# A change to a kernel

A Trainium2 kernel in raw Bass. Each change is traced through the code before it is run; then its result is given, and at the end why.

## The inputs

From the reference program:

~~~python
kernel_name = 'mk_cond_seq_d2_seqx_r4_7f09a1'
~~~

The reference program's inputs, by name, type and shape:

~~~text
x: float32 [4, 512, 256]
cond_2048: float32 [4, 512]
mask_BxS_ff1: float32 [4, 512]
L0_cond_pos: float32 [512, 1, 32]
L0_cond_rms_w: float32 [256]
L0_cond_w_cond: float32 [512, 512]
L0_cond_w_qkv: float32 [256, 768]
L0_cond_w_out: float32 [256, 256]
L1_cond_norm_w: float32 [256]
L1_cond_norm_b: float32 [256]
L1_cond_q_w: float32 [256, 256]
L1_cond_q_b: float32 [256]
L1_cond_k_w: float32 [256, 256]
L1_cond_k_b: float32 [256]
L1_cond_v_w: float32 [256, 256]
L1_cond_v_b: float32 [256]
L1_cond_emb_w: float32 [512, 512]
L1_cond_emb_b: float32 [512]
L1_cond_sb_norm_w: float32 [256]
L1_cond_sb_norm_b: float32 [256]
L1_cond_out_w: float32 [256, 256]
L1_cond_out_b: float32 [256]
~~~

## The kernel

This version passes the check below. Parts that the changes do not touch are left out, as marked.

~~~python
from contextlib import ExitStack
import concourse.bass as bass
from concourse import mybir
F32 = mybir.dt.float32
F16 = mybir.dt.float16
BF16 = mybir.dt.bfloat16
ALU = mybir.AluOpType
ACT = mybir.ActivationFunctionType
AX = mybir.AxisListType
P = 128
B, S, C, H = 4, 512, 256, 16
DH = C // H
HALF = DH // 2
TPB = S // P
NT = B * TPB
CT = C // P
COND = 2 * C
KC = COND // P
G = 4
NG = H // G
KT = TPB
W = DH + 1
W32 = 32
# ... lines 24 to 31 stand in the diff
NA, ND = 4, 3
SLOTS = 4
SHIFTS = 3
VALUES = 3
# ... lines 36 to 42 stand in the diff
def spread(pieces):
    table = {}
    for step, by_tile in pieces.items():
        for k, names in enumerate(by_tile):
            table[step, k] = names
    return table
def turn(kind, b):
    return ("turn", kind, b, 0), ("turn", kind, b, 1)
def qk(layer, b, *chunks):
    return tuple(("qk", layer, b, i) for i in chunks)
def v(layer, b):
# ... lines 54 to 71 stand in the diff
    _other = v(0, 3)[1:] if _b == 0 else v(1, _b - 1)[1:]
    PIECES[_s] = (turn("f0", _b), (), *one(y(0, _b)))
    PIECES[_s + 1] = (_other, (), (), ())
    PIECES[_s + 2] = (turn("p1", _b), qk(1, _b, 0), qk(1, _b, 1), qk(1, _b, 2))
    PIECES[_s + 3] = (qk(1, _b, 3), (), v(1, _b)[:1], ())
PIECES[20] = (qk(1, LAST, 3), (), v(1, LAST)[:1], v(1, LAST)[1:])
PIECES[22] = (*one(turn("f1", 0)), (), ())
PIECES[23] = ((), (), y(1, 0)[:1], ())
PIECES[24] = ((), (), (), y(1, 0)[1:])
PIECES[26] = (*one(turn("f1", 1)), (), ())
PIECES[27] = ((), (), y(1, 1)[:1], ())
PIECES[28] = ((), (), (), y(1, 1)[1:])
PIECES[30] = (*one(turn("f1", 2)), (), ())
PIECES[31] = ((), *one(y(1, 2)), ())
STATISTICS = {}
for _b in range(B):
    STATISTICS[5 + NG * _b, 3] = ("p1", _b, 0)
    STATISTICS[6 + NG * _b, 0] = ("p1", _b, 1)
for _b in range(B - 1):
# ... lines 91 to 147 stand in the diff
MAXED = [h for op, h in KEY_TILE if op == "max"]
def scored(s, k):
    return A["score", s, k, SCORED[-1]] + 1
def maxed(s):
    return D["max", s, KT - 1, MAXED[-1]] + 1
def turned(use):
    return A[("turn",) + use + (CT - 1,)] + 1
def await_read(engine, q, use):
    kind, b = USES[use]
    layer = int(kind[1])
    if kind[0] == "p":
        engine.wait_ge(q.a_made, max(A["v", layer, b, 1], A["qk", layer, b, 3]) + 1)
    else:
        engine.wait_ge(q.d_made, D["y", layer, b, 1] + 1)
def await_shift(engine, q, n):
    if n in POOL_SHIFTS:
        engine.wait_ge(q.pool_shift, POOL_SHIFTS.index(n) + 1)
    else:
        engine.wait_ge(q.shift_made, dve_shifts(n))
def dve_shifts(n):
    return n + 1 - len([i for i in POOL_SHIFTS if i <= n])
# ... lines 169 to 182 left out
def build(nc, x, condT, mask, tables, vecs, w_cond, w_qkv, w_out, w_qkv1, v_b, emb_w, out_w, out_b, out):
# ... lines 184 to 187 left out
    with ExitStack() as ctx:
        def sb(name, shape, dt=F32):
            return ctx.enter_context(nc.sbuf_tensor(name, shape, dt))
        bank = [ctx.enter_context(nc.psum_tensor(f"bank{i}", [P, 512], F32))[:, :] for i in range(8)]
        m.a_banks, m.d_banks, m.ACC = bank[0:NA], bank[NA:NA + ND], bank[NA + ND]
        m.X = sb("X", [P, NT, C])
        m.O = [sb(f"O{i}", [P, TPB, C]) for i in range(2)]
        m.XN = [sb(f"XN{i}", [P, TPB, C]) for i in range(2)]
# ... lines 196 to 201 left out
        m.kx = sb("kx", [P, B, 512], F16)
        m.kx0 = sb("kx0", [P, P], F16)
        m.idle = sb("idle", [P, 512], F16)
        m.shift = [sb(f"shift{i}", [P, 2, 512], F16) for i in range(SHIFTS)]
# ... lines 206 to 220 left out
        m.condT = sb("condT", [P, KC, B])
        m.es = sb("es", [P, KC, B])
# ... lines 223 to 231 left out
        m.moments = {kind: sb(f"moments_{kind}", [P, NT, 2]) for kind in ("p0", "p1", "f1")}
        m.last_stats = sb("last_stats", [P, TPB, 2, 6])
# ... lines 234 to 237 left out
        m.rstd = {kind: sb(f"rstd_{kind}", [P, NT]) for kind in ("p0", "p1", "f1")}
# ... lines 239 to 242 left out
        m.roped = [[sb(f"roped{e}{i}", [P, 512]) for i in range(2)] for e in range(2)]
        m.parts = sb("parts", [P, 2, 4, 512], F16)
# ... lines 245 to 250 left out
        q.a_made = sem("a_made")
        q.a_done = sem("a_done")
        q.d_made = sem("d_made")
        q.d_done = sem("d_done")
# ... lines 255 to 261 left out
        q.xn_made = sem("xn_made")
# ... lines 263 to 266 left out
        q.rope_dve = sem("rope_dve")
# ... lines 268 to 278 left out
        q.rstd0_made = sem("rstd0_made")
# ... lines 280 to 282 left out
        q.es_step = sem("es_step")
# ... lines 284 to 288 left out
        q.units_made = sem("units_made")
        q.high_made = sem("high_made")
# ... lines 291 to 295 left out
        q.last_step = sem("last_step")
# ... lines 297 to 305 left out
        q.cond_in = sem("cond_in")
        q.vecs_in = sem("vecs_in")
        q.wc_in = sem("wc_in")
        q.w0_in = sem("w0_in")
        q.w1_in = sem("w1_in")
        q.emb_in = sem("emb_in")
# ... lines 312 to 343 left out
def tensor(nc, pe, m, q):
# ... lines 345 to 348 left out
    def d_free(place):
        if place >= ND:
            pe.wait_ge(q.d_done, place - ND + 1)
        return d_bank(m, place)
    def score(s, k, h):
        slot, keys = s % SLOTS, slice(k * P, (k + 1) * P)
        i, rows = half(h)
        bank = a_free(A["score", s, k, h])
        nc.tensor.matmul(bank, m.k_s[slot][rows, i, keys], m.q_s[slot][rows, i, :], start=True, stop=False)
    def shift(s, k, h):
        layer, b = s // (B * NG), s // NG % B
        i, rows = half(h)
        if k == 0 and h == SCORED[0]:
            pe.wait_ge(q.shift_in[s % SHIFTS], 32 * (s // SHIFTS + 1))
            pe.wait_ge(q.units_made, 6)
            if layer and b == 0:
                pe.wait_ge(q.mask_rows, 64)
        keys = m.kx[rows, b, k * P:(k + 1) * P] if layer else m.kx0[rows, :]
        nc.tensor.matmul(a_bank(m, A["score", s, k, h]), keys, m.shift[s % SHIFTS][rows, i, :],
                         start=False, stop=True).then_inc(q.a_made, 1)
    def row_score(n, k, h):
        slot, queries = n % SLOTS, slice(k * P, (k + 1) * P)
        i, rows = half(h)
        if k == 0 and h == MAXED[0]:
            pe.wait_ge(q.operands_in[slot], 32 * (n // SLOTS + 1))
        bank = d_free(D["max", n, k, h])
        nc.tensor.matmul(bank, m.q_s[slot][rows, i, queries], m.k_s[slot][rows, i, :],
                         start=True, stop=True).then_inc(q.d_made, 1)
    def values(s, k):
        pu, g = divmod(s, NG)
        if k == 0:
# ... lines 380 to 386 left out
            elif g == 0:
                pe.wait_ge(q.v_made, KT * (pu - B + 1))
# ... lines 389 to 394 left out
    def turn_shift(n):
        bank = a_free(A["shift", n]).bitcast(F16)
        await_shift(pe, q, n)
        nc.tensor.transpose(bank[0:G * 2 * KT, 0:P], m.neg_max[n % 2][:, :, :, :, :].rearrange("p a l i q -> p (a l i q)"),
                            m.ident16[:, :]).then_inc(q.a_made, 1)
    def turn_output(s):
        bank = d_free(D["output", s])
        pe.wait_ge(q.acc_copied, s + 1)
        for t in range(KT):
            last = nc.tensor.transpose(bank[:, t * P:(t + 1) * P], m.oT[:, t * P:(t + 1) * P], m.ident[:, :])
        last.then_inc(q.d_made, 1)
    def turn_tokens(piece):
        _, kind, b, h = piece
        bank = a_free(A[piece])
        if kind == "f0":
            pe.wait_ge(q.d_done, D["output", NG * b + NG - 1] + 1)
            src = m.O[b % 2]
        else:
# ... lines 413 to 419 left out
            elif h == 0:
                pe.wait_ge(q.xn_made, TPB * n)
# ... lines 422 to 424 left out
    def queries_keys(piece):
        _, layer, b, i = piece
        use = USES.index((("p0", "p1")[layer], b))
        bank = a_free(A[piece])
        if i == 0:
            pe.wait_ge((q.w0_in, q.w1_in)[layer], 16)
            pe.wait_ge(q.a_done, turned(USES[use]))
        for k in range(CT):
            last = nc.tensor.matmul(bank, m.wqkv[layer][:, k, i * P:(i + 1) * P], m.xT[use % 2][:, k, :],
                                    start=(k == 0), stop=(k == CT - 1))
        last.then_inc(q.a_made, 1)
    def token_values(piece):
        _, layer, b, j = piece
        use = USES.index((("p0", "p1")[layer], b))
        bank = a_free(A[piece])
        for t in range(2):
            at = slice((2 * j + t) * P, (2 * j + t + 1) * P)
            for k in range(CT):
                last = nc.tensor.matmul(bank[:, t * C:(t + 1) * C], m.xT[use % 2][:, k, at],
                                        m.wqkv[layer][:, k, 2 * C:3 * C], start=(k == 0), stop=(k == CT - 1))
        last.then_inc(q.a_made, 1)
    def tokens_out(piece):
        _, layer, b, j = piece
        use = USES.index((("f0", "f1")[layer], b))
        bank = d_free(D[piece])
        if j == 0:
            pe.wait_ge(q.late_in, 64)
            if layer:
                pe.wait_ge(q.silu_made, CT * (b + 1))
            else:
                pe.wait_ge(q.a_done, turned(USES[use]))
        for t in range(2):
            at = slice((2 * j + t) * P, (2 * j + t + 1) * P)
            for k in range(CT):
                last = nc.tensor.matmul(bank[:, t * C:(t + 1) * C], m.xT[use % 2][:, k, at], m.wo[layer][:, k, :],
                                        start=(k == 0), stop=(k == CT - 1))
        last.then_inc(q.d_made, 1)
    def conditioning(piece, vector, chunks):
        bank = d_free(D[piece])
        for c in chunks:
            for k in range(KC):
                last = nc.tensor.matmul(bank[:, c * B:(c + 1) * B], m.wc[:, k, c * P:(c + 1) * P], vector[:, k, :],
                                        start=(k == 0), stop=(k == KC - 1))
        last.then_inc(q.d_made, 1)
    def keep_busy(count, bank):
        for _ in range(count):
            nc.tensor.matmul(bank, m.idle[:, 0:P], m.idle[:, :], start=True, stop=True)
    def last_batch():
        values(GROUPS - 1, KT - 1)
        pe.wait_ge(q.d_done, len(D))
        for p in range(PAIRS):
            pe.wait_ge(q.last_copied, p + 1)
            for t in pair(p):
                last = nc.tensor.transpose(m.d_banks[p][:, t % 2 * P:(t % 2 + 1) * P], m.oT[:, t * P:(t + 1) * P],
                                               m.ident[:, :])
            last.then_inc(q.last_turned, 1)
        keep_busy(LAST_BUSY[0], m.d_banks[2])
        for p in range(PAIRS):
            for t in pair(p):
                pe.wait_ge(q.last_normal, t + 1)
                for h in range(CT):
                    last = nc.tensor.transpose(m.a_banks[CT * p + h][:, t % 2 * P:(t % 2 + 1) * P],
                                               last_normal(m)[:, t, h * P:(h + 1) * P], m.ident[:, :])
            last.then_inc(q.last_tokens, 1)
        keep_busy(LAST_BUSY[1], m.d_banks[2])
        for p in range(PAIRS):
            pe.wait_ge(q.last_silu, CT * (p + 1))
            for t in pair(p):
                for k in range(CT):
                    last = nc.tensor.matmul(sum_bank(m, t)[:, 0:C],
                                            last_tokens(m)[:, k, t * P:(t + 1) * P], m.wo[1][:, k, :],
# ... lines 496 to 538 stand in the diff
        act.wait_ge(q.a_made, place + 1)
        return a_bank(m, place)
    def exponential(s, k, h):
        bank = made(A["score", s, k, h])
        if s and h == SCORED[0]:
            act.wait_ge(q.values_done, KT * (s - 1) + k + 1)
        act.activation(m.probs[k][:, h, :], bank, ACT.Exp, scale=1.0 if s >= B * NG else float(DH) ** -0.5)\
            .then_inc(q.a_done, 1)
    def copy_output(s):
        act.wait_ge(q.values_done, KT * (s + 1))
        if s:
            act.wait_ge(q.d_made, D["output", s - 1] + 1)
        act.activation(m.oT[:, :], m.ACC, ACT.Copy).then_inc(q.acc_copied, 1)
    def copy_shift(n):
        bank = made(A["shift", n]).bitcast(F16)
        if n >= 2:
            act.wait_ge(q.shift_in[(n - 2) % SHIFTS], 32 * ((n - 2) // SHIFTS + 1))
        act.activation(m.shift_rows[n % 2][:, :], bank[0:G * 2 * KT, 0:P], ACT.Copy).then_inc(q.a_done, 1)
    def tokens(piece):
        _, kind, b, h = piece
        use = USES.index((kind, b))
# ... lines 560 to 562 left out
        bank = made(A[piece])
        if kind == "p0":
            act.wait_ge(q.d_done, D["modulate",] + 1)
# ... lines 566 to 568 left out
        if kind == "f0":
            act.activation(to, bank, ACT.Copy).then_inc(q.a_done, 1)
        if kind == "p1":
            act.activation(to, bank, ACT.Identity, bias=m.vecs[:, NORM_B + h:NORM_B + h + 1],
                           scale=m.vecs[:, NORM_W + h:NORM_W + h + 1]).then_inc(q.a_done, 1)
        if kind == "f1":
# ... lines 575 to 578 left out
            scale, bias = m.mod1[:, 0, h, b:b + 1], m.mod1[:, 1, h, b:b + 1]
            act.activation(m.halved[h], bank, ACT.Identity, bias=bias, scale=scale).then_inc(q.halved_made, 1)
            act.activation(m.tanh[h], bank, ACT.Tanh, bias=bias, scale=scale).then_inc(q.a_done, 1)
    def queries_keys(piece):
        _, layer, b, i = piece
        pu, side = B * layer + b, i // 2
        bank = made(A[piece])
        if pu == 2:
            act.wait_ge(q.rope_dve, 6 * (side + 1))
        if pu >= 3:
            act.wait_ge(q.part_pool, 4 * (pu - 3) + 2 * (side + 1))
        if layer:
            at = (K_B if side else Q_B) + i % 2
            act.activation(m.plain[pu % 2][side][:, i % 2, :], bank, ACT.Identity, bias=m.vecs[:, at:at + 1])\
                .then_inc(q.a_done, 1)
        else:
            act.activation(m.plain[pu % 2][side][:, i % 2, :], bank, ACT.Copy).then_inc(q.a_done, 1)
    def token_values(piece):
        _, layer, b, j = piece
        pu = B * layer + b
        bank = made(A[piece])
        if layer:
            if b and j == 0:
                act.wait_ge(q.v_made, KT * b)
            for t in range(2):
                at = MASK + TPB * b + 2 * j + t
                act.activation(m.v_tmp[:, 2 * j + t, :], bank[:, t * C:(t + 1) * C], ACT.Copy,
                               scale=m.vecs[:, at:at + 1]).then_inc((q.v_half, q.a_done)[t], 1)
        else:
            if pu >= VALUES:
                act.wait_ge(q.values_done, KT * NG * (pu - VALUES + 1))
            act.activation(m.v_aug[pu % VALUES][:, 2 * j:2 * j + 2, :, 0:DH].rearrange("p t h d -> p (t h) d"),
                           bank.rearrange("p (n d) -> p n d", d=DH), ACT.Copy).then_inc(q.a_done, 1)
    def last_batch():
        act.wait_ge(q.values_done, KT * GROUPS)
        act.wait_ge(q.d_made, D["output", GROUPS - 2] + 1)
        for p in range(PAIRS):
            act.activation(m.oT[:, columns(p)], m.ACC[:, columns(p)], ACT.Copy).then_inc(q.last_copied, 1)
        act.wait_ge(q.silu_made, CT * LAST)
        for p in range(PAIRS):
            act.wait_ge(q.last_tokens, p + 1)
            for h in range(CT):
                act.activation(m.tanh[h][:, columns(p)], m.a_banks[CT * p + h][:, 0:2 * P], ACT.Tanh,
                               bias=m.mod1[:, 1, h, LAST:B], scale=m.mod1[:, 0, h, LAST:B]).then_inc(q.last_tanh, 1)
    act.dma_start(m.wc[:, :, :], m.in_wc).then_inc(q.wc_in, 16)
    act.wait_ge(q.cond_in, 16)
    act.activation(m.es[:, :, :], m.condT[:, :, :], ACT.Tanh, scale=0.5).then_inc(q.es_step, 1)
# ... lines 626 to 655 stand in the diff
        return engine.tensor_scalar(to[:, t, :], src[:, t, :], m.rstd[kind][:, at:at + 1], None, ALU.mult)
    return engine.tensor_scalar(to[:, t, :], src[:, t, :], m.moments[kind][:, at, 0:1], m.rstd[kind][:, at:at + 1],
                                ALU.subtract, ALU.mult)
def vector(dve, m, q):
    count = [0]
    def stat(ins):
        ins.then_inc(q.stat_step, 1)
# ... lines 663 to 666 left out
    def maximum(n, k, h):
        bank = made(D["max", n, k, h])
        if k == 0 and n >= 2:
            await_shift(dve, q, n - 2)
        to = m.row_max[n % 2][:, h % 2, h // 2, k:k + 1]
        layer, b = n // (B * NG), n // NG % B
        if layer:
            if b == 0:
                dve.wait_ge(q.mask_step, 1)
            dve.tensor_tensor_reduce(m.masked[D["max", n, k, h] % ND][:, :], bank, m.mask_bias[:, b, :], 1.0, LOWEST, ALU.add, ALU.max, to)\
               .then_inc(q.d_done, 1)
        else:
            dve.tensor_reduce(to, bank, AX.X, ALU.max).then_inc(q.d_done, 1)
    def negate(n):
        dve.wait_ge(q.d_done, maxed(n))
        if n >= 2:
            dve.wait_ge(q.a_made, A["shift", n - 2] + 1)
        high, low = m.neg_max[n % 2][:, :, 0, :, :], m.neg_max[n % 2][:, :, 1, :, :]
        row_max = m.row_max[n % 2][:, :, :, :]
        dve.tensor_scalar(high, row_max, -1.0 / UNIT, None, ALU.mult).then_inc(q.shift_high, 1)
# ... lines 687 to 689 left out
    def write_output(s):
        pu, g = divmod(s, NG)
        bank = made(D["output", s]).rearrange("p (t h w) -> p t h w", t=KT, h=G)
        if g == 0 and 2 <= pu < B + 2:
            dve.wait_ge(q.a_made, turned(("f0", pu - 2)))
        if g == 0 and pu >= B + 2:
            dve.wait_ge(q.xn_made, TPB * NORMAL.index(("f1", pu - 2 - B)))
        if s:
            dve.wait_ge(q.d_done, D["output", s - 1] + 1)
        dve.reciprocal(m.inv_sum[:, :, :, :], bank[:, :, :, DH:DH + 1]).then_inc(q.inv_made, 1)
        dve.wait_ge(q.inv_made, s + 1)
        dve.tensor_tensor(m.O[pu % 2][:, :, g * G * DH:(g + 1) * G * DH].rearrange("p t (h d) -> p t h d", d=DH),
                          bank[:, :, :, 0:DH], m.inv_sum[:, :, :, :].broadcast_to([P, KT, G, DH]), ALU.mult)\
           .then_inc(q.d_done, 1)
    def statistics(kind, b, src, t0, tiles):
# ... lines 705 to 710 left out
    def residual(piece):
        _, layer, b, j = piece
        bank = made(D[piece])
        t = TPB * b + 2 * j
        to = m.X[:, t:t + 2, :]
        if layer:
            dve.wait_ge(q.bias_added, b + 1)
        else:
            dve.wait_ge(q.xn_made, TPB * max(b, 1))
        dve.tensor_tensor(to, bank.rearrange("p (t c) -> p t c", c=C), to, ALU.add).then_inc(q.d_done, 1)
    def take_statistics(kind, b, j):
        if kind == "p1":
            dve.wait_ge(q.d_done, D["y", 0, b, j] + 1)
            statistics(kind, b, lambda t: m.X[:, TPB * b + t, :], 2 * j, 2)
        else:
            dve.wait_ge(q.d_done, D["output", NG * (B + b) + NG - 1] + 1)
            statistics(kind, b, lambda t: m.O[b % 2][:, t, :], 0, TPB)
        if j != 0:
            aggregate(kind, b)
    def opening():
        dve.memset(m.idle[:, :], 0.0).then_inc(q.idle_made, 1)
        dve.memset(m.ACC, 0.0).then_inc(q.acc_zero, 1)
        for t in (m.kx0[:, :], m.kx[:, :, :]):
            dve.memset(t, 0.0).then_inc(q.units_made, 1)
        token_statistics(0, 0, 1)
        dve.wait_ge(q.rstd0_made, 1)
        for t in range(TPB):
# ... lines 738 to 755 stand in the diff
            dve.wait_ge(q.x_in[b], 16)
            for t in range(TPB * b, TPB * b + TPB):
                dve.bn_stats(m.stats[:, t, :], m.X[:, t, :]).then_inc(q.p0_moments, 1)
        dve.wait_ge(q.p0_moments, t0 + t1)
        for t in range(t0, t1):
            dve.bn_aggr(m.moments["p0"][:, t, :], m.stats[:, t, :]).then_inc(q.p0_moments, 1)
        dve.wait_ge(q.p0_moments, 2 * t1)
        mean, var = m.moments["p0"][:, t0:t1, 0], m.moments["p0"][:, t0:t1, 1]
        dve.tensor_tensor(m.spread[:, t0:t1], mean, mean, ALU.mult).then_inc(q.p0_spread, 1)
        dve.wait_ge(q.p0_spread, 2 * n + 1)
        dve.scalar_tensor_tensor(m.spread[:, t0:t1], var, 1e-6, m.spread[:, t0:t1], ALU.add, ALU.add)\
           .then_inc(q.p0_spread, 1)
    def rope_begin(i):
        side, two = divmod(i, 2)
        x, z = m.roped[0][i % 2], m.roped[1][i % 2]
        dve.wait_ge(q.a_done, A["qk", 0, 0, 2 * side + 1] + 1)
        if i >= 2:
            dve.wait_ge(q.part_dve, i - 1)
        dve.tensor_tensor(x[:, :], m.plain[0][side][:, two, :], m.cos[two], ALU.mult).then_inc(q.rope_dve, 1)
        dve.tensor_tensor(z[:, :], m.plain[0][side][:, 1 - two, :], m.sin[two], ALU.mult).then_inc(q.rope_dve, 1)
        dve.wait_ge(q.rope_dve, 3 * i + 2)
        dve.tensor_tensor(x[:, :], x[:, :], z[:, :], ALU.add if two else ALU.subtract).then_inc(q.rope_dve, 1)
    def rope_end(i):
        dve.wait_ge(q.high_made, i + 1)
        dve.tensor_tensor(m.parts[:, 1, i, :], m.roped[0][i % 2][:, :], m.parts[:, 0, i, :], ALU.subtract)\
           .then_inc(q.part_dve, 1)
    def modulate():
        bank = made(D["modulate",])[:, 0:KC * B].rearrange("p (k b) -> p k b", b=B)
# ... lines 784 to 787 left out
        dve.tensor_copy(m.mod0_shift[:, :, :], bank[:, CT:2 * CT, :]).then_inc(q.d_done, 1)
    def embed(piece):
        c = piece[1]
        bank = made(D[piece])
        dve.tensor_scalar(m.e[:, c, :], bank[:, c * B:(c + 1) * B], 0.5, m.vecs[:, EMB_B + c:EMB_B + c + 1],
                          ALU.mult, ALU.add).then_inc(q.d_done, 1)
    def last_batch():
        O = m.O[LAST % 2]
        steps_done = TPB
        for p in range(PAIRS):
            at = slice(2 * p, 2 * p + 2)
            bank = m.d_banks[p][:, 0:2 * P].rearrange("p (t h w) -> p t h w", t=2, h=G)
            dve.wait_ge(q.last_turned, p + 1)
            dve.wait_ge(q.d_done, D["output", GROUPS - 2] + 1)
            dve.reciprocal(m.inv_sum[:, at, :, :], bank[:, :, :, DH:DH + 1]).then_inc(q.last_step, 1)
            steps_done += 1
            dve.wait_ge(q.last_step, steps_done)
            dve.tensor_tensor(O[:, at, EARLY:C].rearrange("p t (h d) -> p t h d", d=DH), bank[:, :, :, 0:DH],
                              m.inv_sum[:, at, :, :].broadcast_to([P, 2, G, DH]), ALU.mult).then_inc(q.last_step, 1)
            steps_done += 1
            dve.wait_ge(q.last_step, steps_done)
            for t in pair(p):
                dve.bn_stats(m.last_stats[:, t, 1, :], O[:, t, EARLY:C]).then_inc(q.last_step, 1)
            steps_done += 2
            dve.wait_ge(q.last_step, steps_done)
            for t in pair(p):
                dve.bn_aggr(m.last_moments[:, t, :], m.last_stats[:, t, :, :].rearrange("p n w -> p (n w)"))\
                   .then_inc(q.last_step, 1)
            steps_done += 2
            dve.wait_ge(q.last_step, steps_done)
# ... lines 818 to 820 left out
        for t in range(TPB):
            dve.wait_ge(q.last_rstd, t // 2 + 1)
            dve.tensor_scalar(last_normal(m)[:, t, :], O[:, t, :], m.last_moments[:, t, 0:1], m.last_rstd[:, t:t + 1],
                              ALU.subtract, ALU.mult).then_inc(q.last_normal, 1)
        dve.wait_ge(q.mod1_step, 7)
        dve.wait_ge(q.silu_made, CT * LAST)
        await_read(dve, q, len(USES) - 3)
        for p in range(PAIRS):
            for h in range(CT):
                dve.wait_ge(q.last_tanh, CT * p + h + 1)
                dve.tensor_scalar(m.halved[h][:, columns(p)], m.a_banks[CT * p + h][:, 0:2 * P], m.mod1[:, 0, h, LAST:B],
                                  m.mod1[:, 1, h, LAST:B], ALU.mult, ALU.add).then_inc(q.last_halved, 1)
                dve.wait_ge(q.last_halved, CT * p + h + 1)
                dve.scalar_tensor_tensor(last_tokens(m)[:, h, columns(p)], m.tanh[h][:, columns(p)], 1.0,
                                         m.halved[h][:, columns(p)], ALU.add, ALU.mult).then_inc(q.last_silu, 1)
        dve.wait_ge(q.bias_added, B)
        for t in range(TPB):
            to = m.X[:, TPB * LAST + t, :]
# ... lines 839 to 864 stand in the diff
    use = USES.index(("f1", b))
    engine.wait_ge(q.a_done, A[piece] + 1)
    engine.wait_ge(q.halved_made, CT * b + h + 1)
    await_read(engine, q, use - 2)
    return use % 2, h
def gpsimd(pool, m, q):
    def normal(kind, b):
        n = NORMAL.index((kind, b))
        if kind == "p0":
            pool.wait_ge(q.rstd0_made, b + 1)
        if n >= 2:
            pool.wait_ge(q.a_made, turned(NORMAL[n - 2]))
        src = m.O[b % 2] if kind == "f1" else m.X[:, TPB * b:TPB * b + TPB, :]
        for t in range(TPB):
            normal_tile(pool, m, kind, src, m.XN[n % 2], t, TPB * b + t).then_inc(q.xn_made, 1)
    def rstd(kind, b):
        n = (0 if kind == "p1" else B) + b
        at = slice(TPB * b, TPB * b + TPB)
        order = [("p1", i) for i in range(B)] + [("f1", i) for i in range(B)]
        pool.wait_ge(q.moments_made, TPB * (moments_order.index((kind, b)) + 1))
# ... lines 885 to 887 left out
        pool.tensor_scalar(m.spread[:, at], m.moments[kind][:, at, 1], 1e-5, None, ALU.add).then_inc(q.rstd_step, 1)
        pool.wait_ge(q.rstd_step, 2 * done + 1)
        pool.tensor_tensor(m.rstd[kind][:, at], m.spread[:, at], m.minus_half[:, at], ALU.pow).then_inc(q.rstd_step, 1)
        pool.wait_ge(q.rstd_step, 2 * done + 2)
    def split(pu, i):
# ... lines 893 to 895 left out
        pool.wait_ge(q.a_done, A["qk", layer, b, i] + 1)
        pool.wait_ge(q.parts_out[i], chunk_out(pu - 1))
        pool.tensor_copy(m.parts[:, 0, i, :], m.plain[pu % 2][side][:, c, :]).then_inc(q.rope_pool, 1)
# ... lines 899 to 901 left out
    def rope(b, i):
# ... lines 903 to 905 left out
        pool.wait_ge(q.a_done, A["qk", 0, b, 2 * side + 1] + 1)
# ... lines 907 to 915 left out
        pool.tensor_copy(m.parts[:, 0, i, :], x[:, :]).then_inc(q.rope_pool, 1)
        pool.wait_ge(q.rope_pool, 4 * n + 4)
        pool.tensor_tensor(m.parts[:, 1, i, :], x[:, :], m.parts[:, 0, i, :], ALU.subtract).then_inc(q.part_pool, 1)
    def add_bias(b, j):
# ... lines 920 to 922 left out
        if j == 0:
            pool.wait_ge(q.values_done, KT * NG * (pu - VALUES + 1))
        for t in (2 * j, 2 * j + 1):
            at = MASK + TPB * b + t
            n = TPB * b + t
            if n:
                pool.wait_ge(q.v_made, n)
            pool.tensor_scalar(m.v_bias[:, :], m.vb_row[:, :], m.vecs[:, at:at + 1], None, ALU.mult)\
                .then_inc(q.bias_step, 1)
            pool.wait_ge(q.bias_step, n + 1)
            pool.tensor_tensor(m.v_aug[pu % VALUES][:, t, :, 0:DH],
# ... lines 934 to 942 stand in the diff
    pool.wait_ge(q.ident_made, 2)
    pool.affine_select(out=m.ident[:, :], in_=m.ident[:, :], compare_op=ALU.not_equal, fill=1.0, base=0,
                       pattern=[[-1, P]], channel_multiplier=1).then_inc(q.ident_made, 1)
    pool.wait_ge(q.ident_made, 3)
    pool.tensor_copy(m.ident16[:, :], m.ident[:, :]).then_inc(q.ident_made, 1)
    for t in m.shift:
        pool.memset(t[:, :, :], UNIT).then_inc(q.consts_made, 1)
    for t in m.v_aug:
        pool.memset(t[:, :, :, DH:W], 1.0).then_inc(q.ones_made, 1)
    for n in range(B):
        at = slice(TPB * n, TPB * n + TPB)
        if n == B - 1:
            pool.wait_ge(q.part_dve, 4)
            normal("p0", 2)
# ... lines 957 to 962 stand in the diff
    pool.tensor_tensor(m.es[:, :, :], m.es[:, :, :], m.condT[:, :, :], ALU.mult).then_inc(q.es_step, 1)
    for b in range(1, B):
        for i in range(4):
            if b == 1 and i == 2:
# ... lines 967 to 973 stand in the diff
                .then_inc(q.mask_step, 1)
            pool.tensor_scalar(m.mask_row[:, :], m.mask_row[:, :], -1.0, MASK_VALUE / UNIT, ALU.add, ALU.mult)\
                .then_inc(q.mask_step, 1)
            pool.wait_ge(q.mask_step, 2)
            pool.tensor_copy(m.mask_part[0][:, :], m.mask_row[:, :]).then_inc(q.mask_step, 1)
            pool.wait_ge(q.mask_step, 3)
            pool.tensor_tensor(m.mask_part[1][:, :], m.mask_row[:, :], m.mask_part[0][:, :], ALU.subtract)\
                .then_inc(q.mask_step, 1)
    def modulation():
        pool.wait_ge(q.d_done, D["embed", KC - 1] + 1)
        for h in range(CT):
            for n, at in enumerate((SBN_W, SBN_B)):
                pool.tensor_scalar(m.mod1[:, n, h, :], m.e[:, h, :], 1.0, m.vecs[:, at + h:at + h + 1],
# ... lines 987 to 993 left out
    def project(b):
        rstd("p1", b)
        normal("p1", b)
        at = m.X[:, TPB * b:TPB * b + TPB, :]
        pool.wait_ge(q.xn_made, TPB * NORMAL.index(("p1", b)))
# ... lines 999 to 1010 left out
    def negate(n):
        i = POOL_SHIFTS.index(n)
        pool.wait_ge(q.d_done, maxed(n))
        pool.wait_ge(q.a_made, A["shift", n - 2] + 1)
# ... lines 1015 to 1035 left out
    for p in range(PAIRS):
        at = slice(2 * p, 2 * p + 2)
# ... lines 1038 to 1043 left out
def send_part(engine, m, q, pu, i, part):
    layer = pu // B
    heads = slice(8 * (i % 2), 8 * (i % 2) + 8) if layer else slice(0, H)
    dims = slice(0, DH) if layer else slice(HALF * (i % 2), HALF * (i % 2) + HALF)
    for copy in range(2):
        to = m.k_dram[pu, heads, copy, part, dims, :] if i >= 2 else m.q_dram[pu, heads, part, copy, dims, :]
        engine.dma_start(to, m.parts[:, part, i, :]).then_inc(q.parts_out[i], 16)
def sync(sp, m, q):
    def load_x(b):
        sp.dma_start(m.X[:, b * TPB:(b + 1) * TPB, :], m.x[b].rearrange("(t p) c -> p t c", p=P)).then_inc(q.x_in[b], 16)
    def parts(pu, i):
# ... lines 1055 to 1076 left out
    def operands(n):
# ... lines 1078 to 1080 left out
        if n >= SLOTS:
            sp.wait_ge(q.a_done, scored(n - SLOTS, KT - 1))
        load_queries(n)
        load_keys(n)
    def shift(n):
        sp.wait_ge(q.a_done, A["shift", n] + 1)
        if n >= SHIFTS:
            sp.wait_ge(q.a_done, scored(n - SHIFTS, KT - 1))
        for a in range(2):
            sp.dma_start(m.shift[n % SHIFTS][ROWS * a:ROWS * a + 2, :, :], m.shift_rows[n % 2][16 * a:16 * a + 16, :])\
                .then_inc(q.shift_in[n % SHIFTS], 16)
    def output(b, j):
        sp.wait_ge(q.d_done, D["y", 1, b, j] + 1)
# ... lines 1094 to 1096 left out
    sp.dma_start(m.condT[:, :, :], m.in_condT).then_inc(q.cond_in, 16)
# ... lines 1098 to 1112 left out
    sp.wait_ge(q.d_made, D["modulate",] + 1)
    sp.dma_start(m.wc[:, :, :], m.emb_w).then_inc(q.emb_in, 16)
# ... lines 1115 to 1135 left out
    for t, tiles in ((0, 2), (2, 1), (3, 1)):
        sp.wait_ge(q.last_added, t + tiles)
        at = TPB * LAST + t
# ... lines 1139 to 1141 left out
def kernel(**inputs):
# ... lines 1143 to 1166 left out
    for name, a in laid.items():
        a = np.ascontiguousarray(a)
        arrays[f"in_{name}"] = a
        args.append(nc.dram_tensor(f"in_{name}", a.shape, mybir.dt.from_np(a.dtype), kind="ExternalInput").ap())
    args.append(nc.dram_tensor("y", (B, S, C), F32, kind="ExternalOutput").ap())
# ... lines 1172 to 1174 left out
~~~

## The check

Each version is built for the chip and then run in the instruction-level simulator with its race detector on. The run must end, and the outputs must be finite and agree with the reference within bounds. A version can fail by a data race, a semaphore race, a deadlock, NaN or inf, wrong values, a read of memory that it has not written, or a refusal by the build. The simulator fills memory that was never written with NaN and refuses most reads of bytes that still belong to an earlier tile.

## Change 1, to the kernel above

~~~diff
--- before.py
+++ after.py
@@ -24,8 +24,6 @@
 ROWS = 2 * 2 * DH
 LAYERS = 2
 GROUPS = LAYERS * B * NG
-LEAD = 2
-FIRST = -3
 UNIT = 64.0
 MASK_VALUE = 1e6
 LOWEST = -3e38
@@ -36,7 +34,6 @@
 KEY_TILE = (("score", 1), ("score", 2), ("shift", 1), ("shift", 2), ("max", 1), ("pieces", None), ("output", None),
             ("max", 3), ("score", 0), ("score", 3), ("shift", 0), ("shift", 3), ("max", 0), ("maxima", None),
             ("values", None), ("max", 2))
-OPENING_TILE = (("max", 1), ("max", 3), ("max", 0), ("pieces", None), ("maxima", None), ("max", 2))
 RMS_W, NORM_W, NORM_B, Q_B, K_B, SBN_W, SBN_B, EMB_B, MASK = 0, 2, 4, 6, 8, 10, 12, 14, 18
 VECS = MASK + NT
 LAST = B - 1
@@ -54,18 +51,18 @@
     return ("v", layer, b, 0), ("v", layer, b, 1)
 def y(layer, b):
     return ("y", layer, b, 0), ("y", layer, b, 1)
+def maxima(n, j, *heads):
+    return tuple(("max", n, j, h) for h in heads)
+def some(*names):
+    return tuple(("piece", name) for name in names)
 def one(pair):
     return ((pair[0],), (pair[1],))
 PIECES = {
-    -3: ((("modulate",),) + turn("p0", 0), qk(0, 0, 0, 1, 2, 3), v(0, 0)[:1] + turn("p0", 1) + v(0, 0)[1:],
-         qk(0, 1, 0, 1, 2, 3) + v(0, 1)),
-    -2: (turn("p0", 2), qk(0, 2, 0), qk(0, 2, 1), qk(0, 2, 2)),
-    -1: (qk(0, 2, 3), (), *one(v(0, 2))),
-    0: ((), (), turn("p0", 3), qk(0, 3, 0)),
-    1: ((), qk(0, 3, 1), (("embed", 0),), qk(0, 3, 2)),
-    2: ((), qk(0, 3, 3), (("embed", 1),), (("embed", 2),)),
-    3: ((("embed", 3),), (), (), ()),
-    4: ((), (), (), v(0, 3)[:1]),
+    0: ((), qk(0, 3, 1), (), ()),
+    1: (qk(0, 3, 2), (), qk(0, 3, 3), ()),
+    2: ((("embed", 0),), (), (("embed", 1),), ()),
+    3: ((("embed", 2),), (), (("embed", 3),), ()),
+    4: (v(0, 3)[:1], (), (), ()),
 }
 for _b in range(B):
     _s = 5 + NG * _b
@@ -91,57 +88,77 @@
     STATISTICS[20 + NG * _b, 3] = ("f1", _b, None)
 PAIRS = TPB // 2
 EARLY = (NG - 1) * G * DH
-FIRST_BUSY = (11, 8, 6)
+FIRST_BUSY = 14
 LAST_BUSY = (14, 7)
 PIECES = spread(PIECES)
-ROW_SCORES = {(-2, k): ((0, k),) for k in range(KT)}
-ROW_SCORES.update({(0, 0): ((1, 0), (1, 1)), (0, 1): ((1, 2), (1, 3)), (0, 2): ((2, 0),), (0, 3): ((2, 1),),
-                   (1, 0): ((2, 2), (2, 3)), (1, 1): ((3, 0),), (1, 2): ((3, 1),), (1, 3): ((3, 2),),
-                   (2, 0): ((3, 3), (4, 0)), (2, 1): ((4, 1),), (2, 2): ((4, 2),), (2, 3): ((4, 3),)})
-for _s in range(3, GROUPS - LEAD):
-    ROW_SCORES.update({(_s, k): ((_s + LEAD, k),) for k in range(KT)})
-TURN_AT = {0: (-1, 1), 1: (0, 3), 2: (1, 2), 3: (2, 2)}
-TURN_AT.update({_s: (_s - 1, 1) for _s in range(4, GROUPS)})
+OPENING = (
+    some(("modulate",)) + (("busy", 6),) + some(*turn("p0", 0)) + (("busy", 6),) + some(*qk(0, 0, 0, 1, 2, 3))
+    + some(*v(0, 0)[:1], *turn("p0", 1), *v(0, 0)[1:], *qk(0, 1, 0, 1, 2, 3), *v(0, 1), *turn("p0", 2)) + (("busy", 3),)
+    + maxima(0, 0, 1, 0, 3) + some(*qk(0, 2, 0))
+    + maxima(0, 0, 2) + maxima(0, 1, 1, 0) + some(*qk(0, 2, 1))
+    + maxima(0, 1, 3, 2) + maxima(0, 2, 1) + some(*qk(0, 2, 2))
+    + maxima(0, 2, 0, 3, 2) + some(*qk(0, 2, 3))
+    + maxima(0, 3, 1, 0, 3) + some(*v(0, 2)[:1])
+    + maxima(0, 3, 2) + maxima(1, 0, 1, 0) + some(*v(0, 2)[1:]) + (("maxima", 0),)
+    + maxima(1, 0, 3, 2) + maxima(1, 1, 1) + some(*turn("p0", 3))
+    + maxima(1, 1, 0, 3, 2) + some(*qk(0, 3, 0))
+    + maxima(1, 2, 1, 0, 3, 2)
+)
+ROW_SCORES = {(0, 0): ((1, 3),), (0, 1): ((2, 0), (2, 1)), (0, 2): ((2, 2),), (0, 3): ((2, 3),)}
+for _s in range(1, GROUPS - 2):
+    ROW_SCORES.update({(_s, k): ((_s + 2, k),) for k in range(KT)})
+TURNED = 1
 POOL_SHIFTS = [23, 24, 25, 27, 28, 29, 31]
 PARTS_AT = {-1: ((1, 0), (1, 1)), 0: ((1, 2), (1, 3)), 2: ((2, 0), (2, 1)), 3: ((2, 2), (2, 3)),
             5: ((3, 0), (3, 1)), 6: ((3, 2), (3, 3))}
 for _b in range(B):
     PARTS_AT[8 + NG * _b] = ((B + _b, 0), (B + _b, 1))
     PARTS_AT[9 + NG * _b] = ((B + _b, 2), (B + _b, 3))
-HIGH_BEHIND = [("qk", 0, 0, 2), ("qk", 0, 0, 3), ("v", 0, 0, 0), ("turn", "p0", 1, 1)]
+HIGH_BEHIND = [("qk", 0, 0, 2), ("turn", "p0", 1, 0), ("turn", "p0", 1, 1), ("v", 0, 0, 1)]
 OUT_AT = {25: 0, 29: 1, 32: 2}
 USES = [("p0", 0), ("p0", 1), ("p0", 2), ("p0", 3), ("f0", 0), ("p1", 0), ("f0", 1), ("p1", 1), ("f0", 2), ("p1", 2),
         ("f0", 3), ("p1", 3), ("f1", 0), ("f1", 1), ("f1", 2), ("f1", 3)]
 NORMAL = [u for u in USES if u[0] != "f0"]
 def exists(group):
     return 0 <= group < GROUPS
-def key_tile(s):
-    return KEY_TILE if s >= 0 else OPENING_TILE
-def steps():
-    for s in range(FIRST, GROUPS):
-        for k in range(KT):
-            yield s, k
-def pieces(s, k):
-    return PIECES.get((s, k), ())
 def row_scores(s, k):
     return ROW_SCORES.get((s, k), ())
-def turned_at(s, k):
-    return [n for n in (s, s + 1) if exists(n) and TURN_AT[n] == (s, k)]
+def key_tile(s, k):
+    for op, h in KEY_TILE:
+        if op in ("score", "shift"):
+            yield op, s, k, h
+        if op == "max":
+            for n, j in row_scores(s, k):
+                yield op, n, j, h
+        if op == "pieces":
+            if (s, k) in STATISTICS:
+                yield ("statistics",) + STATISTICS[s, k]
+            for piece in PIECES.get((s, k), ()):
+                yield "piece", piece
+        if op == "output" and k == 2 and s:
+            yield op, s - 1
+        if op == "maxima" and k == TURNED and exists(s + 1):
+            yield op, s + 1
+        if op == "values" and (s or k):
+            yield (op, s, k - 1) if k else (op, s - 1, KT - 1)
+def order():
+    yield from OPENING
+    for s in range(GROUPS):
+        for k in range(KT):
+            yield from key_tile(s, k)
 def places():
     a, d = {}, {}
-    for s, k in steps():
-        for op, h in key_tile(s):
-            if op == "score" and exists(s):
-                a["score", s, k, h] = len(a)
-            for n, j in row_scores(s, k) if op == "max" else ():
-                d["max", n, j, h] = len(d)
-            for n in turned_at(s, k) if op == "maxima" else ():
-                a["shift", n] = len(a)
-            if op == "output" and k == 2 and exists(s - 1):
-                d["output", s - 1] = len(d)
-            for piece in pieces(s, k) if op == "pieces" else ():
-                ring = d if piece[0] in ("y", "modulate", "embed") else a
-                ring[piece] = len(ring)
+    for entry in order():
+        op = entry[0]
+        if op == "score":
+            a[entry] = len(a)
+        if op == "maxima":
+            a["shift", entry[1]] = len(a)
+        if op in ("max", "output"):
+            d[entry] = len(d)
+        if op == "piece":
+            ring = d if entry[1][0] in ("y", "modulate", "embed") else a
+            ring[entry[1]] = len(ring)
     return a, d
 A, D = places()
 SCORED = [h for op, h in KEY_TILE if op == "shift"]
@@ -496,43 +513,40 @@
                                             start=(k == 0), stop=(k == CT - 1))
                 last.then_inc(q.last_sum, 1)
     pe.wait_ge(q.idle_made, 1)
-    keep_busy(FIRST_BUSY[0], m.a_banks[NA - 1])
-    for s, k in steps():
-        for op, h in key_tile(s):
-            if op == "score" and exists(s):
-                score(s, k, h)
-            if op == "shift" and exists(s):
-                shift(s, k, h)
-            for n, j in row_scores(s, k) if op == "max" else ():
-                row_score(n, j, h)
-            if op == "values" and k and exists(s):
-                values(s, k - 1)
-            if op == "values" and k == 0 and exists(s - 1):
-                values(s - 1, KT - 1)
-            for n in turned_at(s, k) if op == "maxima" else ():
-                turn_shift(n)
-            if op == "output" and k == 2 and exists(s - 1):
-                turn_output(s - 1)
-            for piece in pieces(s, k) if op == "pieces" else ():
-                if piece[0] == "turn":
-                    turn_tokens(piece)
-                if piece == ("turn", "p0", 0, 1):
-                    keep_busy(FIRST_BUSY[2], m.a_banks[NA - 1])
-                if piece[0] == "qk":
-                    queries_keys(piece)
-                if piece[0] == "v":
-                    token_values(piece)
-                if piece[0] == "y":
-                    tokens_out(piece)
-                if piece[0] == "modulate":
-                    pe.wait_ge(q.cond_in, 16)
-                    pe.wait_ge(q.wc_in, 16)
-                    conditioning(piece, m.condT, range(KC))
-                    keep_busy(FIRST_BUSY[1], m.a_banks[NA - 1])
-                if piece[0] == "embed":
-                    pe.wait_ge(q.emb_in, 16)
-                    pe.wait_ge(q.es_step, 3)
-                    conditioning(piece, m.es, piece[1:])
+    keep_busy(FIRST_BUSY, m.d_banks[ND - 1])
+    for op, *at in order():
+        if op == "score":
+            score(*at)
+        if op == "shift":
+            shift(*at)
+        if op == "max":
+            row_score(*at)
+        if op == "values":
+            values(*at)
+        if op == "maxima":
+            turn_shift(*at)
+        if op == "output":
+            turn_output(*at)
+        if op == "busy":
+            keep_busy(at[0], m.d_banks[ND - 1])
+        if op == "piece":
+            piece, = at
+            if piece[0] == "turn":
+                turn_tokens(piece)
+            if piece[0] == "qk":
+                queries_keys(piece)
+            if piece[0] == "v":
+                token_values(piece)
+            if piece[0] == "y":
+                tokens_out(piece)
+            if piece[0] == "modulate":
+                pe.wait_ge(q.cond_in, 16)
+                pe.wait_ge(q.wc_in, 16)
+                conditioning(piece, m.condT, range(KC))
+            if piece[0] == "embed":
+                pe.wait_ge(q.emb_in, 16)
+                pe.wait_ge(q.es_step, 3)
+                conditioning(piece, m.es, piece[1:])
     last_batch()
 def scalar(act, m, q):
     def made(place):
@@ -626,30 +640,30 @@
     act.wait_ge(q.x_in[0], 16)
     act.dma_start(m.wqkv[0][:, :, :], m.in_wqkv).then_inc(q.w0_in, 16)
     act.wait_ge(q.vecs_in, 16)
-    for s, k in steps():
-        for op, h in key_tile(s):
-            if op == "shift" and exists(s):
-                exponential(s, k, h)
-            if op == "values" and k == 0 and exists(s - 1):
-                copy_output(s - 1)
-            for n in turned_at(s, k) if op == "maxima" else ():
-                copy_shift(n)
-            for piece in pieces(s, k) if op == "pieces" else ():
-                if piece == ("qk", 0, 0, 2):
-                    act.wait_ge(q.rstd0_made, 2)
-                    for t in range(TPB):
-                        act.activation(m.XN[1][:, t, :], m.X[:, TPB + t, :], ACT.Copy,
-                                       scale=m.rstd["p0"][:, TPB + t:TPB + t + 1]).then_inc(q.xn_made, 1)
-                if piece[0] == "turn":
-                    tokens(piece)
-                if piece[0] == "qk":
-                    queries_keys(piece)
-                if piece[0] == "v":
-                    token_values(piece)
-                if piece in HIGH_BEHIND:
-                    i = HIGH_BEHIND.index(piece)
-                    act.wait_ge(q.rope_dve, 3 * i + 3)
-                    act.activation(m.parts[:, 0, i, :], m.roped[0][i % 2][:, :], ACT.Copy).then_inc(q.high_made, 1)
+    for op, *at in order():
+        if op == "shift":
+            exponential(*at)
+        if op == "values" and at[1] == KT - 1:
+            copy_output(at[0])
+        if op == "maxima":
+            copy_shift(*at)
+        if op == "piece":
+            piece, = at
+            if piece == ("qk", 0, 0, 2):
+                act.wait_ge(q.rstd0_made, 2)
+                for t in range(TPB):
+                    act.activation(m.XN[1][:, t, :], m.X[:, TPB + t, :], ACT.Copy,
+                                   scale=m.rstd["p0"][:, TPB + t:TPB + t + 1]).then_inc(q.xn_made, 1)
+            if piece[0] == "turn":
+                tokens(piece)
+            if piece[0] == "qk":
+                queries_keys(piece)
+            if piece[0] == "v":
+                token_values(piece)
+            if piece in HIGH_BEHIND:
+                i = HIGH_BEHIND.index(piece)
+                act.wait_ge(q.rope_dve, 3 * i + 3)
+                act.activation(m.parts[:, 0, i, :], m.roped[0][i % 2][:, :], ACT.Copy).then_inc(q.high_made, 1)
     last_batch()
 def normal_tile(engine, m, kind, src, to, t, at):
     if kind == "p0":
@@ -738,18 +752,18 @@
             normal_tile(dve, m, "p0", m.X[:, 0:TPB, :], m.XN[0], t, t).then_inc(q.xn0_made, 1)
         modulate()
         token_statistics(1, 1, 2)
-        token_statistics(2, 2, 3)
+        dve.wait_ge(q.units_made, 2)
+        for t in (m.kx0[:, :], m.kx[:, :, :]):
+            for a in range(2):
+                dve.memset(t[ROWS * a:ROWS * a + 2], UNIT).then_inc(q.units_made, 1)
         dve.wait_ge(q.tables_in, 64)
         for i in range(4):
             rope_begin(i)
             if i:
                 rope_end(i - 1)
         rope_end(3)
-        token_statistics(3, 3, B)
-        dve.wait_ge(q.units_made, 2)
-        for t in (m.kx0[:, :], m.kx[:, :, :]):
-            for a in range(2):
-                dve.memset(t[ROWS * a:ROWS * a + 2], UNIT).then_inc(q.units_made, 1)
+        for b in (2, 3):
+            token_statistics(b, b, b + 1)
     def token_statistics(n, b0, b1):
         t0, t1 = TPB * b0, TPB * b1
         for b in range(b0, b1):
@@ -839,26 +853,26 @@
             dve.wait_ge(q.last_sum, t + 1)
             dve.tensor_tensor(to, sum_bank(m, t)[:, 0:C], to, ALU.add).then_inc(q.last_added, 1)
     opening()
-    for s, k in steps():
-        for op, h in key_tile(s):
-            for n, j in row_scores(s, k) if op == "max" else ():
-                maximum(n, j, h)
-            if op == "output" and k == 2 and exists(s - 1):
-                write_output(s - 1)
-                if s - 1 == GROUPS - 2:
-                    dve.wait_ge(q.d_done, D["output", s - 1] + 1)
-                    for t in range(TPB):
-                        dve.bn_stats(m.last_stats[:, t, 0, :], m.O[LAST % 2][:, t, 0:EARLY]).then_inc(q.last_step, 1)
-            if op == "pieces" and (s, k) in STATISTICS:
-                take_statistics(*STATISTICS[s, k])
-            for piece in pieces(s, k) if op == "pieces" else ():
-                if piece[0] == "y":
-                    residual(piece)
-                if piece[0] == "embed":
-                    embed(piece)
-        for n, j in row_scores(s, k):
-            if j == KT - 1 and n not in POOL_SHIFTS:
+    for op, *at in order():
+        if op == "max":
+            maximum(*at)
+            n, j, h = at
+            if (j, h) == (KT - 1, MAXED[-1]) and n not in POOL_SHIFTS:
                 negate(n)
+        if op == "output":
+            write_output(*at)
+            if at[0] == GROUPS - 2:
+                dve.wait_ge(q.d_done, D["output", GROUPS - 2] + 1)
+                for t in range(TPB):
+                    dve.bn_stats(m.last_stats[:, t, 0, :], m.O[LAST % 2][:, t, 0:EARLY]).then_inc(q.last_step, 1)
+        if op == "statistics":
+            take_statistics(*at)
+        if op == "piece":
+            piece, = at
+            if piece[0] == "y":
+                residual(piece)
+            if piece[0] == "embed":
+                embed(piece)
     last_batch()
 def silu_ready(engine, q, piece):
     _, _, b, h = piece
@@ -934,9 +948,9 @@
                                m.v_bias[:, :].rearrange("p (h d) -> p h d", d=DH),
                                m.v_tmp[:, t, :].rearrange("p (h d) -> p h d", d=DH), ALU.add).then_inc(q.v_made, 1)
     moments_order = []
-    for s, k in steps():
-        if (s, k) in STATISTICS and STATISTICS[s, k][2] != 0:
-            moments_order.append(STATISTICS[s, k][:2])
+    for op, *at in order():
+        if op == "statistics" and at[2] != 0:
+            moments_order.append(tuple(at[:2]))
     rstd_order = [u for u in NORMAL if u[0] != "p0"]
     pool.memset(m.minus_half[:, :], -0.5).then_inc(q.ident_made, 1)
     pool.memset(m.ident[:, :], 0.0).then_inc(q.ident_made, 1)
@@ -957,6 +971,7 @@
         pool.wait_ge(q.p0_spread, 2 * n + 2)
         pool.tensor_tensor(m.rstd["p0"][:, at], m.spread[:, at], m.minus_half[:, at], ALU.pow)\
             .then_inc(q.rstd0_made, 1)
+    normal("p0", 3)
     pool.wait_ge(q.es_step, 1)
     pool.tensor_scalar(m.es[:, :, :], m.es[:, :, :], 1.0, None, ALU.add).then_inc(q.es_step, 1)
     pool.wait_ge(q.es_step, 2)
@@ -967,7 +982,6 @@
                 pool.wait_ge(q.shift_made, 1)
             rope(b, i)
         if b == 1:
-            normal("p0", 3)
             pool.wait_ge(q.shift_made, 3)
             pool.wait_ge(q.mask_in, 32)
             pool.tensor_scalar(m.mask_bias[:, :, :], m.mask_bias[:, :, :], -1.0, MASK_VALUE, ALU.add, ALU.mult)\
~~~

### Trace

1. Hunks in order.
- `LEAD`, `FIRST` and `OPENING_TILE` go.
- `maxima` and `some` arrive. Negative `PIECES` keys go, and steps 0 to 4 are re-placed.
- `OPENING` is a flat list, `ROW_SCORES` is respread, `TURN_AT` becomes `TURNED = 1`, and `HIGH_BEHIND` is reordered.
- `key_tile`, `order` and `places` now number the A ring (4 banks) and the D ring (3 banks).
- The tensor, scalar, vector and gpsimd walks use `order()`. Warm-up matmuls move from `a_banks[NA - 1]` to `d_banks[ND - 1]`.
- The DVE opening puts statistics for batches 2 and 3 after the ropes, and the unit memsets before them.
- Pool issues `normal("p0", 3)` before the `es` work.

2. Do the tuples unpack correctly? `("piece", piece)` gives `at == [piece]`, and `piece, = at` takes it. `places` stores `a[entry]` for scores, `("shift", n)` for maxima, and `d[entry]` for max and output, which match the keys in `A["score", s, k, h]` and `D["output", s]`. `("modulate",)` equals `D["modulate",]`. Statistics yields kind, b, j, so `at[2] != 0` keeps the old filter. All names are bound before use.

3. Is every row score present once? Group 0: tile 0 heads 1,0,3 then 2; tile 1 heads 1,0 then 3,2; tile 2 heads 1 then 0,3,2; tile 3 heads 1,0,3 then 2. Group 1: tiles 0 to 2 in OPENING, tile 3 at (0,0). Group 2: tiles 0 and 1 at (0,1), then (0,2), (0,3). Groups 3 to 31 come from steps 1 to 29. `MAXED` is 1,3,0,2. Each group starts with head 1, so `operands_in` is waited first, and ends tile 3 with head 2, so `maxed(n)` covers all sixteen.

4. D ring: modulate 0, max(0,0,1) 1, max(0,0,0) 2. Could the warm-up matmuls clobber a live bank? They write D bank 2 up to the busy 3, before place 2 is first used. Nothing reads their output, and PE matmuls complete in program order by the Trainium skill's TensorE page. The next use has `start=True`. This closes.

5. HIGH_BEHIND on ACT: entries sit behind qk(0,0,2), turn p0 1 half 0, half 1, and v(0,0,1), waiting for `rope_dve` 3, 6, 9, 12. DVE order is begin0, begin1, end0, begin2, end1, begin3, end2, end3. begin0 and begin1 need only qk(0,0,1). begin2 needs qk(0,0,3), which ACT finishes before its second high copy, and `part_dve` 1, which needs `high_made` 1. begin3 needs `part_dve` 2, hence `high_made` 2. No wait points backwards.

6. Do the delayed statistics starve Pool? For n=2 Pool waits `p0_spread` 6, now after all ropes. For n=3 it waits `part_dve` 4 and then makes normal p0 2. The ropes need ACT through v(0,0,1). That needs PE turn p0 1, whose XN[1] ACT writes after `rstd0_made` 2, from `token_statistics(1, 1, 2)`, still before the ropes. PE reaches turn p0 2 and waits `xn_made` 8, which Pool can then supply. `p0_moments` targets stay `t0 + t1` and `2 * t1`: batch 2 waits 20 and then 24, correct. Units: two zero memsets, the wait for 2, then four, total 6 as PE asks.

7. Pool `normal("p0", 3)`: it waits `rstd0_made` 4, its own n=3 result, and `a_made` past turn p0 1, so XN[1] is free. `xn_made` goes 4 (ACT), 8, 12. Could Pool's counts meet PE's wait for 4? `part_dve` 4 follows `high_made` 4, behind v(0,0,1), which PE issues after that very wait. The order is fixed. Turn p0 3 asks for 12 and is supplied with no shift wait in between. This move matters: rope(1,2) waits `shift_made` 1, but that now follows the normal.

8. ACT qk(0,3,0) in OPENING waits `part_pool` 2 for plain[1]. Pool does rope(1,0) and rope(1,1) before the `shift_made` wait, and they need qk(0,1,1), done earlier. qk(0,3,2) at (1,0) waits for 4; rope(1,2) and (1,3) need negate(0), already issued. Pool then waits `shift_made` 3, given by negate(2) at (0,3). xT[1] for p0 3 needs the reads of p0 1, both earlier in OPENING. p1 0 at step 7 follows v(0,3,1) at (6,0).

9. Shifts: turn n=0 is in OPENING after max(0,3,2), where DVE calls negate(0). Turn 1 is at (0,1), after negate(1) at (0,0). For n from 2, turn n is at (n-1,1), negate(n) at (n-2,3) for the shifts not in `POOL_SHIFTS`, and, for n from 3, its buffer wait, shift n-2, at (n-3,1). The last, turn 31, is at (30,1). Max for group 2 waits shift 0, and for group 3 shift 1; both are issued.

10. v(0,3) half 0 moves to (4,0). ACT waits `values_done` 16, but values(3,3) comes later in that tile. Is this a cycle? Let score heads 1 and 2 take A places p and p+1, the piece p+2, head 0 p+3, head 3 p+4. ACT has done the exponentials at p and p+1 first; their values wait is 13, met by values(3,0). With a ring of four, place p+4 needs only place p released. PE passes it, issues max0 (DVE has no ACT-blocked work there) and then values(3,3). ACT is released. The cycle opens, with about one place to spare. The lines of `a_free` are left out; the ring size of four and `d_free` suggest the same form.

11. Sync's main loop is left out. PE now asks for operands 1 before turning shift 0; the load order is unseen. In the steady state max(n,0) at (n-2,0) already precedes turn n-1, in both versions, so the same relation holds there. The printed lines show no contrary order.

12. Embeds at (2,0), (2,2), (3,0), (3,2) each carry one chunk; `emb_in` and `es_step` 3 gate them and Pool supplies the latter after normal p0 3. `copy_output` fires only for values with tile index 3, that is s-1 at k=0, as before.

13. Weighing: apart from the wait in step 10, the waits traced above have an earlier source and ring order agrees across engines. The riskiest placement is v(0,3) half 0 waiting for `values_done` 16 ahead of its producer, closed by the four-place A ring. The remaining doubt is Sync's unseen order of operands 1 against shift 0, which would be a hang. The forecast is a pass.

Verdict before the run: it passes the check (chance of passing: 83 in 100).

### Result

The version passed the check.

## Why change 1 passed

A near version failed with a data race:

~~~text
PsumBankConflict: PSUM bank conflict (core 0): PE WRITE(bank3) and the earlier Activation READ(bank3) both use PSUM bank 3, partitions 0-31, and nothing orders them: the earlier instruction is Activation instruction #27 and engine PE is only synchronized with Activation instructions through #25.
Prior Instruction I-4301 : ACT Activation wait:S[a_made]>=16 out=[dt.float32@v_aug1_set+544:[[1088, 128], [17, 32], [1, 16]]] in=[dt.float32@bank3_set:[[512, 128], [1, 512]], 0, 1, 0] func=ActivationFunctionType.Copy  update:S[a_done]++1
[cut]
~~~

From that version to this one:

~~~diff
--- before.py
+++ after.py
@@ -514,5 +514,5 @@
                 last.then_inc(q.last_sum, 1)
     pe.wait_ge(q.idle_made, 1)
-    keep_busy(FIRST_BUSY, m.a_banks[NA - 1])
+    keep_busy(FIRST_BUSY, m.d_banks[ND - 1])
     for op, *at in order():
         if op == "score":
@@ -529,5 +529,5 @@
             turn_output(*at)
         if op == "busy":
-            keep_busy(at[0], m.a_banks[NA - 1])
+            keep_busy(at[0], m.d_banks[ND - 1])
         if op == "piece":
             piece, = at
~~~

The easiest place to break is `("busy", 3)` in `OPENING`. It runs after `turn("p0", 2)`, and `keep_busy` contains no wait on a reader. In the A ring, `v(0, 1)` half 1 takes place 15, so bank 15 mod 4 = 3, and `turn("p0", 2)` takes places 16 and 17 (banks 0 and 1).

The near version wrote these matmuls to `m.a_banks[NA - 1]`, which is bank3. Its message names the Activation read of bank3 into `v_aug1_set` with `wait:S[a_made]>=16`, which is place 15. PE was synchronized only through Activation #25, while that read is #27. This fits a ring wait for place 17 that covers only place 13; the lines of `a_free` are left out. The message does not print the PE instruction; it is likely the busy 3, because the busies before it run when only banks 0 and 1 of the A ring have been used.

The passing line is `keep_busy(at[0], m.d_banks[ND - 1])`, which is bank 6. Before the busy 3 the D ring holds only `modulate`, at place 0 (bank 4). Place 2, `max(0, 0, 0)`, is the first to use bank 6 and comes later on PE with `start=True`, so no other engine reads bank 6 while the fillers write it.

The deciding rule is in the message: two engines on one PSUM bank and the same partitions need an order. The Trainium skill's PSUM page says such an overlap is a hardware error.

The trace in hindsight. The forecast was right. Step 4 decided it: it placed the fillers in D bank 2 before place 2 is first used, with no reader. It did not ask why A bank 3 would have been unsafe, and step 13 ranked `v(0,3)` half 0 as riskier. Step 1 is inexact where it says that `HIGH_BEHIND` is reordered: two of its four entries are replaced, `("qk", 0, 0, 3)` and `("v", 0, 0, 0)` by `("turn", "p0", 1, 0)` and `("v", 0, 0, 1)`, and step 5 works from the right list. Step 10 rested on the left-out lines of `a_free`, and step 11 left Sync's unseen order open. The pass settles both for the simulator: no deadlock at `values_done` 16 and none from the order of operands 1 and shift 0. Nothing here was run on a chip.

To carry over. When filler matmuls without a wait are moved among real work, list which ring places already use their bank at that point and whether another engine may still be reading one.
